# A change to a kernel

A Trainium2 kernel in raw Bass. Each change is traced through the code before it is run; then its result is given, and at the end why.

## The inputs

From the reference program:

~~~python
kernel_name = 'mk_adaln_d1_jaxref_r2_60d3a0'
~~~

The reference program's inputs, by name, type and shape:

~~~text
L0_attn_hidden_states: float32 [1, 8192, 512]
L0_attn_Wq: float32 [512, 512]
L0_attn_bq: float32 [512]
L0_attn_Wk: float32 [512, 512]
L0_attn_bk: float32 [512]
L0_attn_Wv: float32 [512, 512]
L0_attn_bv: float32 [512]
L0_attn_Wo: float32 [512, 512]
L0_attn_bo: float32 [512]
L0_ffn_Wv: float32 [512, 512]
L0_ffn_bv: float32 [512]
L0_ffn_Wg: float32 [8, 512]
L0_ffn_bg: float32 [8]
L0_ffn_Wp: float32 [8, 8, 512]
L0_ffn_alpha: float32 []
L0_ffn_g_r: float32 [8]
L0_ffn_b_r: float32 [8]
L0_ffn_g_c: float32 [8]
L0_ffn_b_c: float32 [8]
L0_ffn_W1: float32 [8, 32, 512]
L0_ffn_b1: float32 [8, 32]
L0_ffn_W2: float32 [8, 512, 32]
L0_ffn_b2: float32 [8, 512]
L0_c: float32 [1, 512]
L0_wmod: float32 [512, 3072]
~~~

## The kernel

This version passes the check below. Parts that the changes do not touch are left out, as marked.

~~~python
from contextlib import ExitStack
import concourse.bass as bass
from concourse import mybir
ALU = mybir.AluOpType
ACT = mybir.ActivationFunctionType
AX = mybir.AxisListType
F32 = mybir.dt.float32
F32R = mybir.dt.float32r
P = 128
D = 512
KB = D // P
HEADS = 16
# ... lines 13 to 16 left out
HID = E * INNER
# ... lines 18 to 32 left out
def f32(ap):
    return ap.bitcast(F32)
def wait_count(eng, sem, n):
    if not isinstance(n, int) or n > 0:
        eng.wait_ge(sem, n)
# ... lines 38 to 40 left out
def sweep_pairs(step, first, last):
    for j in range(first, last + 1):
        step(j)
def prep_job(i, n):
    return [j for j in PREP.get(i, [])[n:n + 1] if j]
def live(t, tiles):
    return not isinstance(t, int) or 0 <= t < tiles
# ... lines 48 to 55 left out
def build(nc, x, Wq, bq, Wk, bk, Wv, bv, Wo, bo, fWv, fbv, Wg, bg, Wp, alpha, g_r, b_r, g_c, b_c,
          W1, b1, W2, b2, c, wmod, out):
    T = x.shape[1] // P
    assert T % 2 == 0 and T > PREP_STEPS
    J = T // 2
# ... lines 61 to 68 left out
    with ctx:
        def sb(name, shape, dt=F32, stack=ctx):
            return stack.enter_context(nc.sbuf_tensor(name, shape, dt))
        def sem(name):
            return ctx.enter_context(nc.semaphore(name))
        ps = ctx.enter_context(nc.psum_tensor("ps", [P, 8, D], F32))
        ident = sb("ident", [P, P])
# ... lines 76 to 102 left out
        xn = sb("xn", [P, 2, D])
# ... lines 104 to 197 left out
        aw = sb("aw", [P, 2, HID], F32, late)
        ws = sb("ws", [P, P], F32, late)
        aT_hi = sb("aT_hi", [P, 2, 2 * P], F32R, late)
        wT_hi = sb("wT_hi", [P, P], F32R, late)
        aT_lo = sb("aT_lo", [P, 2, 2 * P], F32R, late)
# ... lines 203 to 288 left out
        qz_done = sem("qz_done")
        xb_done = sem("xb_done")
# ... lines 291 to 316 left out
        aw_done = sem("aw_done")
# ... lines 318 to 323 left out
        x2T_psum = sem("x2T_psum")
        x2T_turned = sem("x2T_turned")
        x2_out = [sem("x2_out0"), sem("x2_out1")]
        x2_back = [sem("x2_back0"), sem("x2_back1")]
        x2Th_done = sem("x2Th_done")
        x2Tl_done = sem("x2Tl_done")
# ... lines 330 to 335 left out
        aT_psum = sem("aT_psum")
        aTh_done = sem("aTh_done")
        aTl_done = sem("aTl_done")
        y_v_done = sem("y_v_done")
        y_psum = sem("y_psum")
# ... lines 341 to 344 left out
        def x1_of(j, h):
            return x1[:, (j % 3 * 2 + h) * D:(j % 3 * 2 + h + 1) * D]
        bank_xT = ps[:, 4, :]
        bank_k, bank_q = ps[:, 6, :], ps[:, 7, :]
        bank_qaT, bank_x2T = ps[:, 4, :], ps[:, 5, :]
        def bank_y(h):
# ... lines 351 to 358 stand in the diff
            return ps[:, 3 + 4 * h, 0:C]
        JOBS = ["sa", "bk"]
        BANK = {"sa": 0, "bk": 2}
        K_BANK, Q_BANK = (5, 6, 7, 2), (3, 5, 7, 4)
        for step_jobs in PREP.values():
# ... lines 364 to 375 left out
        def bank(j):
            return ps[:, BANK[j], :]
        def bank_free(eng, j):
# ... lines 379 to 381 left out
            elif before:
# ... lines 383 to 400 left out
        def quarters(row):
            return row.rearrange("p (j i d) -> p i j d", i=KB, j=KB)
        def natural(row):
            return row.rearrange("p (i j d) -> p i j d", i=KB, j=KB)
        def moved(row, t):
            return quarters(row) if t < 2 else row
        def kept(row, t):
            return natural(row) if t < 2 else row
        block = ctx.enter_context(nc.Block())
        @block.sync
        def _(sp):
# ... lines 412 to 414 left out
            def quarter_load(raw, src, i, signal):
                sp.dma_start(raw[quarter(i), :].rearrange("p (g f) -> p g f", f=P),
                             src[:, i * P:(i + 1) * P].rearrange("(g t) f -> t g f", t=DH)).then_inc(signal, 16)
            def row_load(row, src, signal):
                sp.dma_start(row, src.rearrange("(a n) -> a n", a=1).to_broadcast([P, row.shape[1]])).then_inc(signal, 16)
# ... lines 420 to 426 left out
            def loads(i):
# ... lines 428 to 433 left out
                if i == T - 2:
                    sp.wait_ge(xn_done, T)
                    bx_load(0)
# ... lines 437 to 439 left out
                    q_load(0)
                    q_load(1)
                if i == 3:
                    sp.wait_ge(rows_cleared, 2)
                    for n, src in enumerate((bv, fbv)):
                        for q in range(KB):
                            sp.dma_start(col_in[DH * q:DH * q + 1, n, :],
                                         src.rearrange("(a n) -> a n", a=1)[:, q * P:(q + 1) * P]).then_inc(rows_in, 16)
                    for row, src in ((bo_ga, bo), (fbv_row, fbv)):
                        row_load(row[:], src, rows_in)
# ... lines 450 to 462 left out
                if i == 16:
                    sp.dma_start(bcat[:, 0:HID], b1.rearrange("(a e) i -> a (e i)", a=1).to_broadcast([P, HID])).then_inc(w2_in, 16)
                    row_load(bcat[:, HID + PV:C], bg, w2_in)
                    for n, src in enumerate((b_r, g_r, g_c, b_c)):
                        row_load(rt[:, n, :], src, w2_in)
# ... lines 468 to 482 left out
            def bx_load(j):
                sp.dma_start(xin[:], xt[pair_rows(j), :].rearrange("(h p) d -> p h d", p=P)).then_inc(bx_in, 16)
            def q_load(j):
                wait_count(sp, q_back, 64 * j)
                for i in range(KB):
                    sp.dma_start(q_of(j)[DH * i:DH * (i + 1), :].rearrange("p (n f) -> p n f", f=P),
                                 q_dram[pair_rows(j), i * P:(i + 1) * P].rearrange("(n t) f -> t n f", t=DH)).then_inc(q_back, 16)
            def step(i, s):
                if live(i + 2, T) and not (isinstance(i, int) and i < 0):
                    sp.wait_ge(xn_done, i + 3)
                    sp.dma_start(xn_dram[rows(i + 2), :], xn[:, s, :]).then_inc(xn_out[s], 16)
# ... lines 494 to 508 left out
            sp.wait_ge(xb_done, 1)
            bx_load(1)
            sp.wait_ge(qz_done, 1)
            q_load(2)
            sp.wait_ge(xb_done, 2)
# ... lines 514 to 519 stand in the diff
            def x2_store(j, h):
# ... lines 521 to 528 stand in the diff
            def result_store(j, h):
# ... lines 530 to 549 stand in the diff
        @block.gpsimd
        def _(pool):
            steps = [0]
            def link(ins):
                steps[0] += 1
                ins.then_inc(pool_step, 1)
                pool.wait_ge(pool_step, steps[0])
            link(nc.gpsimd.memset(ident[:], 0.0))
            nc.gpsimd.affine_select(out=ident[:], in_=ident[:], compare_op=ALU.not_equal, fill=1.0,
# ... lines 559 to 569 left out
            def step(i, s):
# ... lines 571 to 574 left out
                if live(i + 1, T):
                    pool.wait_ge(xnh_done, i + 2)
                    pool.wait_ge(xn_done, i + 2)
                    nc.gpsimd.tensor_tensor(moved(xn_lo[:, 1 - s, :], i + 1), kept(xn[:, 1 - s, :], i + 1),
                                            moved(f32(xn_hi[:, 1 - s, :]), i + 1), ALU.subtract).then_inc(xnl_done, 1)
# ... lines 580 to 583 left out
            def biased_x(j):
                pool.wait_ge(bx_in, 16 * (j + 1))
                wait_count(pool, x1_done, 2 * (j - 1))
                nc.gpsimd.tensor_tensor(xb[:, j % 2, :, :], xin[:], bo_ga[:].unsqueeze(1).to_broadcast([P, 2, D]),
                                        ALU.add).then_inc(xb_done, 1)
# ... lines 589 to 595 left out
            def queries_low(j):
                for h in range(2):
                    pool.wait_ge(qTh_done, 2 * j + h + 1)
                    nc.gpsimd.tensor_tensor(qT_lo[:, h, :], qTf[:, h, :], f32(qT_hi[:, h, :]), ALU.subtract).then_inc(qTl_done, 1)
            def probe_norms(j):
                pool.wait_ge(c2_done, j + 1)
                wait_count(pool, cc_done, j)
                nc.gpsimd.tensor_tensor(cn[:].rearrange("p h e -> p (h e)"), c2[:].rearrange("p h e -> p (h e)"),
                                        half[:], ALU.pow).then_inc(cn_done, 1)
# ... lines 605 to 610 left out
            def router_scale(j):
                pool.wait_ge(rve_done, j + 1)
                wait_count(pool, s2_done, j)
                nc.gpsimd.tensor_tensor(rrs[:].rearrange("p h k -> p (h k)"), rve[:], neg_half[:, 0:4],
                                        ALU.pow).then_inc(rrs_done, 1)
# ... lines 616 to 624 left out
            nc.gpsimd.memset(ws[:], 0.0).then_inc(b_cleared, 1)
            q_times_ks(1)
            biased_x(1)
            queries_low(0)
            row_scale(0)
            q_times_ks(2)
            biased_x(2)
            row_scale(1)
# ... lines 633 to 652 stand in the diff
                    biased_x(j + 1)
            sweep_pairs(step_b, 3, J)
        @block.scalar
        def _(act):
            act.wait_ge(c_in, 16)
            nc.scalar.activation(c_col[:, 1, :], c_col[:, 0, :], ACT.Exp, scale=-1.0).then_inc(c_exp, 1)
            def hi_scaled(j, dst, col):
                act.wait_ge(prep_psum, JOB[j] + 1)
                nc.scalar.activation(dst, bank(j)[:, 0:dst.shape[1]], ACT.Copy, scale=col).then_inc(prep_hi, 1)
            def hi_tmp(j, dst):
                act.wait_ge(prep_tmp, TMP[j] + 1)
                nc.scalar.copy(dst, wtmp[:, TMP[j] % 2, :]).then_inc(prep_hi, 1)
            def prepare(i, n):
                for j in prep_job(i, n):
                    b = int(j[-1]) if j[-1].isdigit() else 0
                    if j in ("ga", "gb"):
                        act.wait_ge(prep_psum, JOB[j] + 1)
                        nc.scalar.copy(wtmp[:, 1, :], bank(j)).then_inc(prep_taken, 1)
                    elif j[:2] == "fv":
                        hi_tmp(j, v_hi[:, b, :])
                    elif j[:2] == "w2":
                        hi_tmp(j, w2_hi[:, b, :])
                    elif j[0] == "u":
                        hi_scaled(j, c_hi[:, b, :], cb1_col[:, b:b + 1])
                    elif j == "bc":
                        act.wait_ge(w2_in, 16 * SMALL_LOADS)
                        nc.scalar.activation(al[:, 1:2], al[:, 0:1], ACT.Exp, scale=-1.0).then_inc(al_exp, 1)
            def xT_high(i, s):
# ... lines 681 to 683 left out
                nc.scalar.copy(xT_hi[:, 1 - s, :], bank_xT).then_inc(xTh_done, 1)
            def xn_high(i, s):
# ... lines 686 to 688 left out
                nc.scalar.copy(moved(xn_hi[:, s, :], i), kept(xn[:, s, :], i)).then_inc(xnh_done, 1)
            def evacuate(banks, turn, b, raw_turned, done):
                act.wait_ge(raw_turned, b + 1)
                nc.scalar.copy(turn[b], ps[:, banks[b], :]).then_inc(done, 1)
# ... lines 693 to 711 left out
            for n in range(2):
                nc.scalar.copy(wtmp[:, n, :], ps[:, n, :]).then_inc(rows_kept, 1)
            def step(i, s):
# ... lines 715 to 719 left out
                if live(i, T):
# ... lines 721 to 730 left out
                    nc.scalar.copy(k_hi[:, s, :], kf[:, s, :]).then_inc(kh_done, 1)
                if live(i + 1, T):
                    xn_high(i + 1, 1 - s)
                prepare(i, 1)
# ... lines 735 to 744 stand in the diff
                t = 2 * j + h
                act.wait_ge(qT_done, j + 1)
                wait_count(act, o_psum, t - 1)
                wait_count(act, qTl_done, t - 1)
                nc.scalar.copy(qT_hi[:, h, :], qTf[:, h, :]).then_inc(qTh_done, 1)
            def den_plus_eps(j):
# ... lines 751 to 764 stand in the diff
                nc.scalar.activation(sq[:], zf[:, :, HID:HID + PV], ACT.Square, scale=PD ** -0.5).then_inc(sq_done, 1)
                wait_count(act, hz_done, j)
                nc.scalar.activation(th[:], zf[:, :, 0:HID], ACT.Tanh, scale=0.5).then_inc(th_done, 1)
            def exponentials(j):
                act.wait_ge(sm_done, j + 1)
                wait_count(act, wn_done, j)
                nc.scalar.activation(ex[:], sm[:], ACT.Exp).then_inc(ex_done, 1)
            def deviations(j, h):
                t = 2 * j + h
                act.wait_ge(x1_done, t + 1)
# ... lines 775 to 784 stand in the diff
            def variances_eps(j):
                act.wait_ge(sq_sum_done, 2 * j + 2)
                wait_count(act, brstd_done, j)
# ... lines 788 to 794 stand in the diff
            act.wait_ge(weights_ready, 1)
            for b in (1, 3):
                act.wait_ge(m_block, b + 1)
                nc.scalar.activation(quarters(mt[b]), natural(ps[:, b, :]), ACT.Copy,
                                     scale=ca4_col[:, b:b + 1]).then_inc(mt_act, 1)
            den_plus_eps(0)
            qT_high(0, 0)
            qT_high(0, 1)
            for b in range(KB):
                act.wait_ge(prep_psum, JOB[f"g{b}"] + 1)
                nc.scalar.copy(g_hi[:, b, :], bank(f"g{b}")).then_inc(prep_hi, 1)
            den_plus_eps(1)
            qT_high(1, 0)
# ... lines 808 to 810 left out
            qT_high(1, 1)
            normalised(0, 0)
            normalised(0, 1)
            x2T_high(0, 0)
            deviations(1, 0)
            x2T_high(0, 1)
# ... lines 817 to 820 left out
            den_plus_eps(2)
            normalised(1, 1)
            functions(0)
            x2T_high(1, 0)
            qT_high(2, 0)
            qT_high(2, 1)
# ... lines 827 to 870 stand in the diff
            def link(ins):
                steps[0] += 1
                ins.then_inc(dve_step, 1)
                dve.wait_ge(dve_step, steps[0])
# ... lines 875 to 887 left out
            def normed(i, s):
# ... lines 889 to 895 left out
                dst, src = (xn[:, s, :], xin[:, s, :]) if i < 2 else (quarters(xn[:, s, :]), natural(xin[:, s, :]))
                nc.vector.tensor_scalar(dst, src, mv[:, s, 0:1], rstd[:, s:s + 1],
                                        ALU.subtract, ALU.mult).then_inc(xn_done, 1)
# ... lines 899 to 903 left out
            def xT_low(i, s):
                dve.wait_ge(xTh_done, i + 1)
                wait_count(dve, q_psum, i - 1)
                nc.vector.tensor_tensor(xT_lo[:, s, :], bank_xT, f32(xT_hi[:, s, :]), ALU.subtract).then_inc(xTl_done, 1)
# ... lines 908 to 920 left out
            def accumulate(acc, src, col, first):
                if accs[0]:
                    dve.wait_ge(acc_step, accs[0])
                if first:
                    ins = nc.vector.tensor_scalar(acc, src, col, None, ALU.mult)
                else:
                    ins = nc.vector.scalar_tensor_tensor(out=acc, in0=src, scalar=col, in1=acc, op0=ALU.mult, op1=ALU.add)
# ... lines 928 to 930 left out
            def low(j, src, col, hi, lo):
                dve.wait_ge(prep_hi, HI[j] + 1)
                return nc.vector.scalar_tensor_tensor(out=lo, in0=src, scalar=col, in1=f32(hi),
                                                      op0=ALU.mult, op1=ALU.subtract)
# ... lines 935 to 945 left out
            for n in (0, 1):
# ... lines 947 to 950 left out
                for i in range(KB):
                    last = nc.vector.transpose(groups(mod_turn[quarter(i), n, :]),
                                               natural(ps[quarter(i), n, :])[:, :, i, :])
# ... lines 954 to 981 left out
            def gate(j, v):
# ... lines 983 to 985 left out
                link(nc.vector.tensor_scalar(sign, sign, 1.0, None, ALU.subtract))
# ... lines 987 to 1003 left out
            def tmp_low(j, lo, hi):
                dve.wait_ge(prep_tmp, TMP[j] + 1)
                dve.wait_ge(prep_hi, HI[j] + 1)
                return nc.vector.tensor_tensor(lo, wtmp[:, TMP[j] % 2, :], f32(hi), ALU.subtract)
            LOGITS = slice(HID + PV, C)
            def prepare(i, n):
                for j in prep_job(i, n):
                    b = int(j[-1]) if j[-1].isdigit() else 0
                    if j[0] == "v":
                        dve.wait_ge(v_in, 16 * KB)
                        nc.vector.transpose(quarters(wvT[:, b, :]),
# ... lines 1015 to 1019 left out
                    if j[:3] == "cat":
# ... lines 1021 to 1026 left out
                        nc.vector.tensor_scalar(catT[:, b, LOGITS], catT[:, b, LOGITS], small[:, 1:2], None,
                                                ALU.subtract).then_inc(cat_done, 1)
# ... lines 1029 to 1049 left out
                    elif j == "bv":
                        taken_by(nc.vector.tensor_tensor(bvp_col[:], bank(j)[:, 0:KB], bv_col, ALU.add), j)
                    elif j == "sb":
                        nc.vector.tensor_copy(sb_col[:], bank(j)[:, 0:KB])
                        taken_by(nc.vector.tensor_scalar(cb1_col[:], bank(j)[:, KB:2 * KB], 1.0, None, ALU.add), j)
                    elif j[:2] == "fv":
                        tmp_low(j, v_lo[:, b, :], v_hi[:, b, :])
                        accumulate(acc_fv[:], bank(j), sb_col[:, b:b + 1], b == 0)
                    elif j[0] == "u":
                        low(j, bank(j)[:, 0:C], cb1_col[:, b:b + 1], c_hi[:, b, :], c_lo[:, b, :])
                        accumulate(acc_c[:], bank(j)[:, 0:C], sb_col[:, b:b + 1], False)
                    elif j == "bc":
# ... lines 1062 to 1065 left out
                        link(nc.vector.tensor_scalar(bcat[:, LOGITS], bcat[:, LOGITS], small[:, 1:2], None, ALU.subtract))
                        taken_by(nc.vector.tensor_tensor(bf_row[:], bank(j)[:, 0:C], bcat[:], ALU.add), j)
                    elif j == "bfv":
                        taken_by(nc.vector.tensor_tensor(b2raw[:], bank(j), b2raw[:], ALU.add), j)
                        link(nc.vector.tensor_tensor(b2raw[:], b2raw[:], gb, ALU.mult))
                        for h in range(2):
# ... lines 1072 to 1074 left out
                            link(nc.vector.tensor_tensor(b2st[lo, h, :], b2raw[lo, :], f32(b2st[lo, h, :]), ALU.subtract))
# ... lines 1076 to 1107 left out
            def step(i, s):
# ... lines 1109 to 1134 left out
                if live(i, T):
# ... lines 1136 to 1144 left out
                    nc.vector.tensor_tensor(k_lo[:, s, :], kf[:, s, :], f32(k_hi[:, s, :]), ALU.subtract).then_inc(kl_done, 1)
# ... lines 1146 to 1158 left out
            def denominators(j):
                dve.wait_ge(qks_done, j + 1)
                wait_count(dve, deneps_done, j)
                nc.vector.tensor_reduce(den[:].rearrange("p h n -> p (h n)"), qks[:].rearrange("p h (n d) -> p (h n) d", d=DH),
                                        AX.X, ALU.add).then_inc(den_done, 1)
            def inverses(j):
                dve.wait_ge(deneps_done, j + 1)
                wait_count(dve, qz_done, j)
                nc.vector.reciprocal(zr[:], den_eps[:]).then_inc(zr_done, 1)
            def scaled_q(j):
                dve.wait_ge(zr_done, j + 1)
                wait_count(dve, qT_done, j)
                nc.vector.tensor_tensor(
                    qz[:].rearrange("p h (n d) -> p (h n) d", d=DH),
                    q_of(j).rearrange("p (n d) -> p n d", d=DH),
                    zr[:].rearrange("p h n -> p (h n)").unsqueeze(2).to_broadcast([P, 2 * HEADS, DH]),
                    ALU.mult).then_inc(qz_done, 1)
            def residual(j, h):
                t = 2 * j + h
                dve.wait_ge(o_psum, t + 1)
                dve.wait_ge(xb_done, j + 1)
                wait_count(dve, neg_mean_done, t - 1)
                nc.vector.scalar_tensor_tensor(out=x1_of(j, h), in0=bank_o(h), scalar=1.0, in1=xb[:, j % 2, h, :],
                                               op0=ALU.mult, op1=ALU.add,
                                               accum_out=row_sum[:, h:h + 1]).then_inc(x1_done, 1)
            def x2T_low(j, h):
                t = 2 * j + h
# ... lines 1186 to 1193 stand in the diff
                t = 2 * j + h
                dve.wait_ge(qTh_done, t + 1)
                nc.vector.tensor_tensor(qT_lo[:, h, :], qTf[:, h, :], f32(qT_hi[:, h, :]), ALU.subtract).then_inc(qTl_done, 1)
            def turned_q(j):
                dve.wait_ge(qz_done, j + 1)
# ... lines 1199 to 1209 stand in the diff
                wait_count(dve, th_done, j)
                nc.vector.tensor_tensor(zf[:, h, 0:C], bank_f(h), bf_row[:], ALU.add).then_inc(zf_done, 1)
            def probes(j):
                dve.wait_ge(sq_done, j + 1)
                wait_count(dve, cn_done, j)
                nc.vector.tensor_reduce(c2[:].rearrange("p h e -> p (h e)"), sq[:].rearrange("p h (e q) -> p (h e) q", q=PD),
                                        AX.X, ALU.add).then_inc(c2_done, 1)
            def finished(j, h):
                t = 2 * j + h
                dve.wait_ge(y_psum, t + 1)
                if isinstance(j, int) and j == 0:
                    dve.wait_ge(q_out[h], landed(T - 2 + h, h))
                wait_count(dve, stored[h], 16 * j)
                nc.vector.tensor_tensor(out_t[:, h, :], bank_v(j, h),
                                        x1_of(j, h), ALU.add).then_inc(fin_done, 1)
# ... lines 1225 to 1228 left out
            def variances(j):
                dve.wait_ge(cn_done, j + 1)
                nc.vector.tensor_reduce(csum[:], cn[:], AX.X, ALU.add).then_inc(csum_done, 1)
                dve.wait_ge(csum_done, j + 1)
                nc.vector.scalar_tensor_tensor(out=zf[:, :, C:C + E], in0=over(csum[:], [P, 2, E]), scalar=-1.0 / E,
                                               in1=cn[:], op0=ALU.mult, op1=ALU.add).then_inc(cc_done, 1)
                dve.wait_ge(cc_done, j + 1)
                rc = zf[:, :, HID + PV:C + E]
                nc.vector.tensor_tensor(rsq[:].rearrange("p h k e -> p h (k e)"), rc, rc, ALU.mult).then_inc(rsq_done, 1)
                nc.vector.tensor_tensor(rcg[:].rearrange("p h k e -> p h (k e)"), rc,
                                        g_rows.unsqueeze(1).to_broadcast([P, 2, 2 * E]), ALU.mult).then_inc(rcg_done, 1)
                dve.wait_ge(rsq_done, j + 1)
                nc.vector.tensor_reduce(rvar[:], rsq[:].rearrange("p h k e -> p (h k) e"), AX.X, ALU.add).then_inc(rvar_done, 1)
                dve.wait_ge(rvar_done, j + 1)
                nc.vector.tensor_scalar(rve[:], rvar[:], 1.0 / E, EPS, ALU.mult, ALU.add).then_inc(rve_done, 1)
            def scores(j):
                dve.wait_ge(rrs_done, j + 1)
                dve.wait_ge(rcg_done, j + 1)
                nc.vector.tensor_tensor(s2[:], rcg[:], rrs[:].unsqueeze(3).to_broadcast([P, 2, 2, E]),
                                        ALU.mult).then_inc(s2_done, 1)
                dve.wait_ge(s2_done, j + 1)
                nc.vector.tensor_tensor(s3[:], s2[:, :, 0, :], s2[:, :, 1, :], ALU.add).then_inc(s3_done, 1)
                dve.wait_ge(s3_done, j + 1)
                nc.vector.tensor_tensor(sx[:, :, 0:E], s3[:], bias_row.unsqueeze(1).to_broadcast([P, 2, E]),
                                        ALU.add).then_inc(sx_done, 1)
                dve.wait_ge(sx_done, j + 1)
                for h in range(2):
                    nc.vector.max(m8[:, h, :], sx[:, h, 0:E]).then_inc(m8_done, 1)
                dve.wait_ge(m8_done, 2 * j + 2)
                nc.vector.tensor_copy(top[:, :, 0:2], m8[:, :, 0:2]).then_inc(top_done, 1)
                nc.vector.tensor_tensor(sm[:], sx[:, :, 0:E], over(m8[:, :, 0], [P, 2, E]), ALU.subtract).then_inc(sm_done, 1)
                dve.wait_ge(top_done, j + 1)
                for h in range(2):
                    nc.vector.match_replace(marked[:, h, 0:14], top[:, h, :], sx[:, h, 0:14], TAKEN).then_inc(marked_done, 1)
            def weights(j):
                dve.wait_ge(ex_done, j + 1)
                dve.wait_ge(marked_done, 2 * j + 2)
                nc.vector.scalar_tensor_tensor(out=wn[:], in0=marked[:, :, 0:E], scalar=TAKEN, in1=ex[:],
                                               op0=ALU.is_equal, op1=ALU.mult).then_inc(wn_done, 1)
                dve.wait_ge(wn_done, j + 1)
                nc.vector.tensor_reduce(wsum[:], wn[:], AX.X, ALU.add).then_inc(wsum_done, 1)
                dve.wait_ge(wsum_done, j + 1)
                nc.vector.reciprocal(winv[:], wsum[:]).then_inc(winv_done, 1)
                dve.wait_ge(winv_done, j + 1)
                nc.vector.tensor_tensor(wt[:], wn[:], over(winv[:], [P, 2, E]), ALU.mult).then_inc(wt_done, 1)
                dve.wait_ge(wt_done, j + 1)
                dve.wait_ge(hz_done, j + 1)
                wait_count(dve, aT_psum, 2 * j)
                ws_pair = ws[:].rearrange("p (h r e) -> p h r e", h=2, r=2)
                nc.vector.tensor_copy(ws_pair[:, :, :, 0:E].bitcast(F32R),
                                      wt[:].unsqueeze(2).to_broadcast([P, 2, 2, E])).then_inc(wth_done, 1)
                nc.vector.tensor_tensor(
                    aw[:].rearrange("p h (e i) -> p h e i", i=INNER),
                    hz[:].rearrange("p h (e i) -> p h e i", i=INNER),
                    wt[:].unsqueeze(3).to_broadcast([P, 2, E, INNER]), ALU.mult)
                dve.wait_ge(wth_done, j + 1)
                nc.vector.tensor_tensor(ws_pair[:, :, 0, E:2 * E], wt[:], ws_pair[:, :, 0, 0:E],
                                        ALU.subtract).then_inc(aw_done, 1)
            def scaled_moment(b):
                dve.wait_ge(m_block, b + 1)
                nc.vector.tensor_scalar(quarters(mt[b]), natural(ps[:, b, :]), ca4_col[:, b:b + 1], None,
# ... lines 1290 to 1299 left out
            denominators(0)
            inverses(0)
            full("kv")
            dve.wait_ge(kv_cleared, 1)
            for i in range(KB):
                last = nc.vector.tensor_tensor(kvm[quarter(i), :, quarter(i)],
# ... lines 1306 to 1308 left out
            scaled_q(0)
            turned_q(0)
            denominators(1)
            for b in range(KB):
                j = f"g{b}"
                dve.wait_ge(prep_hi, HI[j] + 1)
                nc.vector.tensor_tensor(g_lo[:, b, :], bank(j), f32(g_hi[:, b, :]), ALU.subtract).then_inc(prep_taken, 1)
            inverses(1)
            scaled_q(1)
            turned_q(1)
            residual(0, 0)
            residual(0, 1)
            qT_low(1, 0)
            q_biased(T - 1, 1)
            qT_low(1, 1)
            residual(1, 0)
            x2T_low(0, 0)
            residual(1, 1)
            x2T_low(0, 1)
            denominators(2)
            biased(0, 0)
            biased(0, 1)
            inverses(2)
            scaled_q(2)
            probes(0)
            gated(0)
            turned_q(2)
            x2T_low(1, 0)
            qT_low(2, 0)
# ... lines 1338 to 1399 stand in the diff
        def _(pe):
            pe.wait_ge(dve_const, 1)
            pe.wait_ge(pool_const, 1)
            def three(dst, parts, start, stop, low_ready=None, n_low=0, taken=None, between=None):
                for n, (ah, al_, bh, bl) in enumerate(parts):
                    if taken is not None:
                        pe.wait_ge(prep_taken, TAKE[taken[n]] + 1)
                    nc.tensor.matmul(dst, ah, bh, start=start and n == 0, stop=False)
                    nc.tensor.matmul(dst, ah, bl, start=False, stop=False)
                if between is not None:
                    between()
                if low_ready is not None:
                    pe.wait_ge(low_ready, n_low)
                for n, (ah, al_, bh, bl) in enumerate(parts):
                    last = nc.tensor.matmul(dst, al_, bh, start=False, stop=stop and n == len(parts) - 1)
                return last
            def transposes(j, raw, fb):
                bank_free(pe, j)
                for n in range(KB):
                    last = nc.tensor.transpose(natural(bank(j))[:, :, n, :], raw[:, n, fb * P:(fb + 1) * P], ident[:])
# ... lines 1420 to 1423 left out
            def warm_up(bank, n):
                for _ in range(n):
                    nc.tensor.matmul(ps[:, bank, 0:P], ones[:], ones[:], start=True, stop=True)
# ... lines 1427 to 1434 left out
            def turn_x(t, s):
                pe.wait_ge(xn_done, t + 1)
                wait_count(pe, xTl_done, t)
                for b in range(KB):
                    last = nc.tensor.transpose(bank_xT[:, b * P:(b + 1) * P], xn[:, s, b * P:(b + 1) * P], ident[:])
                last.then_inc(xTb_done, 1)
            def turn_weight(raw, b, bank_of, done):
                for n in range(KB):
                    last = nc.tensor.transpose(ps[:, bank_of[b], n * P:(n + 1) * P], raw[:, n, b * P:(b + 1) * P], ident[:])
                last.then_inc(done, 1)
            def bias_rows(j, turn):
                bank_free(pe, j)
                for b in range(KB):
                    last = nc.tensor.matmul(bank(j), sa1_col[:, b:b + 1].to_broadcast([P, P]), turn[b],
# ... lines 1449 to 1455 left out
            for b in range(KB):
                pe.wait_ge(wma_in[b], 16)
                last = nc.tensor.matmul(ps[:, 0, :], c_col[:, 2, b:b + 1].to_broadcast([P, P]), wm_in[:, 0, b, :],
# ... lines 1459 to 1461 left out
            nc.tensor.matmul(ps[:, 1, :], ones[:], mod1[:], start=True, stop=True).then_inc(prep_psum, 1)
# ... lines 1463 to 1471 left out
            def prepare(i, n):
                for j in prep_job(i, n):
# ... lines 1474 to 1479 left out
                    elif j in SUMS:
                        pe.wait_ge(mod2_done, KB * (SUMS[j] + 1))
                        sum_rows(j, mod2[:, SUMS[j], :])
                    elif j == "bv":
# ... lines 1484 to 1486 left out
                    elif j == "sb":
# ... lines 1488 to 1491 left out
                    elif j[:2] == "fv":
                        pe.wait_ge(fv_in, 16 * KB)
                        transposes(j, raw_fv, b)
                    elif j[0] == "u":
# ... lines 1496 to 1501 left out
                    elif j == "bc":
                        pe.wait_ge(acc_step, SUMMED["u3"] + 1)
                        sum_rows(j, acc_c[:])
                    elif j == "bfv":
# ... lines 1506 to 1527 left out
            def moment(i, s):
# ... lines 1529 to 1534 left out
                for b in range(KB):
                    blk = slice(b * P, (b + 1) * P)
                    last = three(ps[:, b, :], [(xn_hi[:, s, blk], xn_lo[:, s, blk], k_hi[:, s, :], k_lo[:, s, :])],
# ... lines 1538 to 1563 left out
            def out_product(j, h, between=None):
                t = 2 * j + h
                pe.wait_ge(qTh_done, t + 1)
                wait_count(pe, x1_done, t - 1)
                three(bank_o(h), [(qT_hi[:, h, b * P:(b + 1) * P], qT_lo[:, h, b * P:(b + 1) * P],
                                g_hi[:, b, :], g_lo[:, b, :]) for b in range(KB)], True, True,
                      qTl_done, t + 1, ["g0", "g1", "g2", "g3"] if t == 0 else None, between).then_inc(o_psum, 1)
            def x2_blocks(h):
                return [(xT_hi[:, h, b * P:(b + 1) * P], xT_lo[:, h, b * P:(b + 1) * P]) for b in range(KB)]
            def fused_product(j, h):
                t = 2 * j + h
                pe.wait_ge(x2Th_done, t + 1)
                wait_count(pe, zf_done, t - 1)
                three(bank_f(h), [(*a, c_hi[:, b, :], c_lo[:, b, :]) for b, a in enumerate(x2_blocks(h))],
                      True, True, x2Tl_done, t + 1).then_inc(f_psum, 1)
            def value_product(j, h):
                t = 2 * j + h
                if j == J - 1:
                    pe.wait_ge(x1_done, t + 1)
                else:
                    wait_count(pe, fin_done, t - 1)
                three(bank_v(j, h), [(*a, v_hi[:, b, :], v_lo[:, b, :]) for b, a in enumerate(x2_blocks(h))],
# ... lines 1586 to 1615 stand in the diff
            out_product(1, 0)
            out_product(1, 1, lambda: turn_x2(0, 0))
            turn_x2(0, 1)
            pe.wait_ge(zq_done, T)
            fused_product(0, 0)
            fused_product(0, 1)
            value_product(0, 0)
# ... lines 1623 to 1653 stand in the diff
        "L0_attn_bv", "L0_attn_Wo", "L0_attn_bo", "L0_ffn_Wv", "L0_ffn_bv", "L0_ffn_Wg", "L0_ffn_bg",
        "L0_ffn_Wp", "L0_ffn_alpha", "L0_ffn_g_r", "L0_ffn_b_r", "L0_ffn_g_c", "L0_ffn_b_c", "L0_ffn_W1",
        "L0_ffn_b1", "L0_ffn_W2", "L0_ffn_b2", "L0_c", "L0_wmod"]
def kernel(**inputs):
    import numpy as _np
# ... lines 1659 to 1674 left out
~~~

## The check

Each version is built for the chip and then run in the instruction-level simulator with its race detector on. The run must end, and the outputs must be finite and agree with the reference within bounds. A version can fail by a data race, a semaphore race, a deadlock, NaN or inf, wrong values, a read of memory that it has not written, or a refusal by the build. The simulator fills memory that was never written with NaN and refuses most reads of bytes that still belong to an earlier tile.

## Change 1, to the kernel above

~~~diff
--- before.py
+++ after.py
@@ -351,8 +351,10 @@
             return ps[:, h, :]
         def bank_v(j, h):
             return bank_o(h) if j == J - 1 else bank_y(h)
-        def bank_h(j, h):
-            return bank_x2T if (j, h) == (J - 1, 1) else bank_qaT
+        FIRST_TURNED, LAST_TURNED = 3, J - 2
+        two_aT = ps[:, 4:6, 0:2 * P]
+        def by_pe(j):
+            return j < FIRST_TURNED or j > LAST_TURNED
         def bank_o(h):
             return ps[:, 2 + 4 * h, :]
         def bank_f(h):
@@ -514,6 +516,10 @@
             bx_load(2)
             sp.wait_ge(qz_done, 2)
             q_load(3)
+            sp.wait_ge(qz_done, 3)
+            q_load(4)
+            sp.wait_ge(xb_done, 3)
+            bx_load(3)
             q_store(T - 1, 1)
             sp.wait_ge(q_out[0], landed(T - 2, 0))
             sp.wait_ge(q_out[1], landed(T - 1, 1))
@@ -521,8 +527,8 @@
                 sp.wait_ge(x2_done, 2 * j + h + 1)
                 sp.dma_start(x2_dram[rows(2 * j + h), :], xn[:, h, :]).then_inc(x2_out[h], 16)
             def x2_load(j, h):
-                sp.wait_ge(x2_out[h], 16 * (j - 1))
-                wait_count(sp, x2T_turned, 2 * (j - 3) + h + 1)
+                sp.wait_ge(x2_out[h], 16 * (j - 2))
+                wait_count(sp, x2T_turned, 2 * (j - 4) + h + 1)
                 for i in range(KB):
                     sp.dma_start(x2q[DH * i:DH * (i + 1), h, :].rearrange("p (g f) -> p g f", f=P),
                                  x2_dram[rows(2 * j + h), i * P:(i + 1) * P].rearrange("(g t) f -> t g f", t=DH)).then_inc(x2_back[h], 16)
@@ -530,20 +536,21 @@
                 sp.wait_ge(fin_done, 2 * j + h + 1)
                 sp.dma_start(ot[rows(2 * j + h), :], out_t[:, h, :]).then_inc(stored[h], 16)
             def step_b(j):
-                if live(j + 2, J):
-                    sp.wait_ge(qz_done, j + 1)
-                    q_load(j + 2)
-                if live(j + 1, J):
+                if live(j + 3, J):
+                    sp.wait_ge(qz_done, j + 2)
+                    q_load(j + 3)
+                if j > 2 and live(j + 1, J):
                     sp.wait_ge(xb_done, j + 1)
                     bx_load(j + 1)
-                for h in range(2):
-                    if live(j, J):
+                if live(j, J) and not by_pe(j):
+                    for h in range(2):
                         x2_store(j, h)
-                for h in range(2):
-                    if live(j, J):
                         x2_load(j, h)
-                    if live(j - 2, J):
                         result_store(j - 2, h)
+                else:
+                    for h in range(2):
+                        if live(j - 2, J):
+                            result_store(j - 2, h)
             sweep_pairs(step_b, 2, J + 1)
             sp.wait_ge(stored[0], landed(T - 2, 0))
             sp.wait_ge(stored[1], landed(T - 1, 1))
@@ -633,20 +640,21 @@
             q_times_ks(3)
             probe_norms(0)
             router_scale(0)
-            probe_norms(1)
+            pool.wait_ge(aw_done, 1)
             q_times_ks(4)
             row_scale(2)
+            probe_norms(1)
+            router_scale(1)
             biased_x(3)
-            router_scale(1)
             queries_low(3)
             def step_b(j):
                 if live(j + 2, J):
-                    pool.wait_ge(qz_done, j + 2)
+                    pool.wait_ge(aw_done, j - 1)
                     q_times_ks(j + 2)
+                if live(j + 1, J):
+                    queries_low(j + 1)
                 if live(j, J):
                     row_scale(j)
-                if live(j + 1, J):
-                    queries_low(j + 1)
                 probe_norms(j - 1)
                 router_scale(j - 1)
                 if live(j + 1, J):
@@ -735,10 +743,12 @@
             sweep_tiles(step, 0, T - 1)
             def x2T_high(j, h):
                 t = 2 * j + h
-                if j < 2:
+                if j < FIRST_TURNED:
                     act.wait_ge(x2T_psum, t + 1)
+                elif by_pe(j):
+                    act.wait_ge(x2T_psum, 2 * FIRST_TURNED + h + 1)
                 else:
-                    act.wait_ge(x2T_turned, t - 3)
+                    act.wait_ge(x2T_turned, 2 * (j - FIRST_TURNED) + h + 1)
                 wait_count(act, y_v_done, t - 1)
                 nc.scalar.copy(xT_hi[:, h, :], bank_x2T).then_inc(x2Th_done, 1)
             def qT_high(j, h):
@@ -751,14 +761,11 @@
                 act.wait_ge(den_done, j + 1)
                 wait_count(act, zr_done, j)
                 nc.scalar.activation(den_eps[:], den[:], ACT.Copy, bias=1e-6).then_inc(deneps_done, 1)
-            def aT_high(j, h):
-                t = 2 * j + h
-                act.wait_ge(aT_psum, t + 1)
-                wait_count(act, y_psum, t - 1)
-                if h == 0:
-                    wait_count(act, y_psum, t)
-                    nc.scalar.copy(wT_hi[:], bank_qaT[:, 2 * P:3 * P])
-                nc.scalar.copy(aT_hi[:, h, :], bank_h(j, h)[:, 0:2 * P]).then_inc(aTh_done, 1)
+            def aT_high(j):
+                act.wait_ge(aT_psum, j + 1)
+                wait_count(act, y_psum, 2 * j)
+                nc.scalar.copy(wT_hi[:], bank_qaT[:, 2 * P:3 * P])
+                nc.scalar.copy(aT_hi[:], two_aT).then_inc(aTh_done, 1)
             def functions(j):
                 act.wait_ge(zf_done, 2 * j + 2)
                 wait_count(act, c2_done, j)
@@ -775,10 +782,10 @@
                 wait_count(act, shift_done, j)
                 nc.scalar.activation(neg_mean[:, h:h + 1], row_sum[:, h:h + 1], ACT.Copy,
                                      scale=-1.0 / D).then_inc(neg_mean_done, 1)
-                if j < 3:
+                if j <= FIRST_TURNED:
                     wait_count(act, x2T_psum, t - 1)
                 else:
-                    act.wait_ge(x2_out[h], 16 * (j - 2))
+                    act.wait_ge(x2_out[h], 16 * (j - FIRST_TURNED))
                 act.wait_ge(neg_mean_done, t + 1)
                 nc.scalar.activation(xn[:, h, :], x1_of(j, h), ACT.Square, bias=neg_mean[:, h:h + 1],
                                      accum_out=sq_sum[:, h:h + 1]).then_inc(sq_sum_done, 1)
@@ -788,7 +795,7 @@
                 nc.scalar.activation(veps[:], sq_sum[:], ACT.Copy, bias=EPS, scale=1.0 / D).then_inc(bveps_done, 1)
             def normalised(j, h):
                 act.wait_ge(shift_done, j + 1)
-                dst, src = (xn[:, h, :], x1_of(j, h)) if j < 2 else (quarters(xn[:, h, :]), natural(x1_of(j, h)))
+                dst, src = (xn[:, h, :], x1_of(j, h)) if by_pe(j) else (quarters(xn[:, h, :]), natural(x1_of(j, h)))
                 nc.scalar.activation(dst, src, ACT.Identity, bias=shift[:, h:h + 1],
                                      scale=rstd[:, h:h + 1]).then_inc(x2_done, 1)
             q_exponential(T - 2, 0)
@@ -827,44 +834,45 @@
             x2T_high(1, 1)
             exponentials(0)
             den_plus_eps(3)
-            aT_high(0, 0)
-            functions(1)
             deviations(2, 0)
-            aT_high(0, 1)
+            aT_high(0)
             deviations(2, 1)
             variances_eps(2)
+            functions(1)
             normalised(2, 0)
             normalised(2, 1)
+            x2T_high(2, 0)
             qT_high(3, 0)
             qT_high(3, 1)
             den_plus_eps(4)
-            x2T_high(2, 0)
+            exponentials(1)
+            x2T_high(2, 1)
             def step_b(j):
-                x2T_high(j - 1, 1)
-                exponentials(j - 2)
+                if j > 3 and live(j + 1, J):
+                    qT_high(j + 1, 0)
                 if live(j, J):
                     deviations(j, 0)
-                aT_high(j - 2, 0)
+                if j > 3:
+                    x2T_high(j - 1, 1)
+                if j == 3:
+                    qT_high(4, 0)
+                if live(j + 1, J):
+                    qT_high(j + 1, 1)
                 if live(j, J):
                     deviations(j, 1)
                     variances_eps(j)
-                aT_high(j - 2, 1)
-                if live(j + 1, J):
-                    qT_high(j + 1, 0)
-                    qT_high(j + 1, 1)
+                aT_high(j - 2)
+                if live(j + 2, J):
+                    den_plus_eps(j + 2)
+                functions(j - 1)
                 if live(j, J):
                     normalised(j, 0)
-                functions(j - 1)
-                if live(j, J):
                     normalised(j, 1)
-                if live(j + 2, J):
-                    den_plus_eps(j + 2)
                 if live(j, J):
                     x2T_high(j, 0)
+                exponentials(j - 1)
             sweep_pairs(step_b, 3, J)
-            exponentials(J - 1)
-            aT_high(J - 1, 0)
-            aT_high(J - 1, 1)
+            aT_high(J - 1)
         @block.vector
         def _(dve):
             steps = [0]
@@ -1186,8 +1194,9 @@
                 dve.wait_ge(x2Th_done, t + 1)
                 nc.vector.tensor_tensor(xT_lo[:, h, :], bank_x2T, f32(xT_hi[:, h, :]), ALU.subtract).then_inc(x2Tl_done, 1)
             def turned_x2(j, h):
-                dve.wait_ge(x2_back[h], 64 * (j - 1))
+                dve.wait_ge(x2_back[h], 64 * (j - 2))
                 dve.wait_ge(x2Tl_done, 2 * j + h)
+                dve.wait_ge(aTl_done, j - 1)
                 nc.vector.transpose(bank_x2T.rearrange("p (j g t) -> p g j t", j=KB, g=KB),
                                     x2q[:, h, :].rearrange("p (g j f) -> p g j f", g=KB, j=KB)).then_inc(x2T_turned, 1)
             def qT_low(j, h):
@@ -1199,11 +1208,9 @@
                 wait_count(dve, qTl_done, 2 * j)
                 nc.vector.transpose(qTf[:].rearrange("p h (j g t) -> p h g j t", j=KB, g=KB),
                                     qz[:].rearrange("p h (g j f) -> p h g j f", g=KB, j=KB)).then_inc(qT_done, 1)
-            def aT_low(j, h):
-                t = 2 * j + h
-                dve.wait_ge(aTh_done, t + 1)
-                nc.vector.tensor_tensor(aT_lo[:, h, :], bank_h(j, h)[:, 0:2 * P], f32(aT_hi[:, h, :]),
-                                        ALU.subtract).then_inc(aTl_done, 1)
+            def aT_low(j):
+                dve.wait_ge(aTh_done, j + 1)
+                nc.vector.tensor_tensor(aT_lo[:], two_aT, f32(aT_hi[:]), ALU.subtract).then_inc(aTl_done, 1)
             def biased(j, h):
                 t = 2 * j + h
                 dve.wait_ge(f_psum, t + 1)
@@ -1338,62 +1345,66 @@
             dve.wait_ge(b_cleared, 3)
             variances(0)
             x2T_low(1, 1)
+            qT_low(2, 1)
+            scores(0)
+            weights(0)
             q_feature(T - 1, 1)
-            scores(0)
+            residual(2, 0)
             denominators(3)
-            weights(0)
-            qT_low(2, 1)
+            inverses(3)
+            residual(2, 1)
             biased(1, 0)
+            aT_low(0)
             biased(1, 1)
-            aT_low(0, 0)
-            inverses(3)
-            scaled_q(3)
             probes(1)
             gated(1)
-            residual(2, 0)
+            finished(0, 0)
+            scaled_q(3)
+            finished(0, 1)
             turned_q(3)
-            residual(2, 1)
-            aT_low(0, 1)
-            finished(0, 0)
+            variances(1)
+            x2T_low(2, 0)
             denominators(4)
-            finished(0, 1)
-            variances(1)
-            turned_x2(2, 0)
-            x2T_low(2, 0)
-            turned_x2(2, 1)
             scores(1)
+            weights(1)
+            inverses(4)
+            x2T_low(2, 1)
             def step_b(j):
-                x2T_low(j - 1, 1)
-                weights(j - 2)
                 if live(j, J):
                     residual(j, 0)
-                if live(j + 1, J):
-                    inverses(j + 1)
-                    scaled_q(j + 1)
+                if j == 3:
+                    scaled_q(4)
+                    turned_q(4)
+                elif not by_pe(j - 1):
+                    turned_x2(j - 1, 1)
                 if live(j, J):
                     residual(j, 1)
-                aT_low(j - 2, 0)
-                if live(j + 1, J):
-                    turned_q(j + 1)
+                if j > 3:
+                    x2T_low(j - 1, 1)
+                if live(j + 2, J):
+                    denominators(j + 2)
                 biased(j - 1, 0)
-                aT_low(j - 2, 1)
+                aT_low(j - 2)
+                if live(j + 2, J):
+                    inverses(j + 2)
                 biased(j - 1, 1)
                 probes(j - 1)
                 gated(j - 1)
                 finished(j - 2, 0)
                 if live(j + 2, J):
-                    denominators(j + 2)
+                    scaled_q(j + 2)
                 finished(j - 2, 1)
                 variances(j - 1)
+                if live(j + 2, J):
+                    turned_q(j + 2)
+                if live(j, J) and not by_pe(j):
+                    turned_x2(j, 0)
                 if live(j, J):
-                    turned_x2(j, 0)
                     x2T_low(j, 0)
-                    turned_x2(j, 1)
                 scores(j - 1)
+                weights(j - 1)
             sweep_pairs(step_b, 3, J)
-            weights(J - 1)
-            aT_low(J - 1, 0)
-            aT_low(J - 1, 1)
+            aT_low(J - 1)
             finished(J - 1, 0)
             finished(J - 1, 1)
         @block.tensor
@@ -1586,30 +1597,28 @@
                       True, False).then_inc(y_v_done, 1)
             def expert_product(j, h):
                 t = 2 * j + h
-                pe.wait_ge(aTh_done, t + 1)
+                pe.wait_ge(aTh_done, j + 1)
                 nc.tensor.matmul(bank_v(j, h), wT_hi[:], b2st[:, h, :], start=False, stop=False)
                 three(bank_v(j, h), [(aT_hi[:, h, b * P:(b + 1) * P], aT_lo[:, h, b * P:(b + 1) * P],
                                    w2_hi[:, b, :], w2_lo[:, b, :]) for b in range(2)], False, True,
-                      aTl_done, t + 1).then_inc(y_psum, 1)
+                      aTl_done, j + 1).then_inc(y_psum, 1)
             def turn(dst, src, n):
                 for b in range(n):
                     blk = slice(b * P, (b + 1) * P)
                     last = nc.tensor.transpose(dst[:, blk], src[:, blk], ident[:])
                 return last
-            def turn_hidden(j, h):
-                t = 2 * j + h
+            def turn_hidden(j):
                 pe.wait_ge(aw_done, j + 1)
-                if bank_h(j, h) is bank_qaT:
-                    wait_count(pe, aTl_done, t)
-                else:
-                    pe.wait_ge(x2Tl_done, t + 1)
-                if h == 0:
-                    nc.tensor.transpose(bank_qaT[:, 2 * P:3 * P], ws[:], ident[:])
-                turn(bank_h(j, h), aw[:, h, :], 2).then_inc(aT_psum, 1)
+                wait_count(pe, aTl_done, j)
+                pe.wait_ge(x2Tl_done, min(2 * j + 4, T))
+                nc.tensor.transpose(bank_qaT[:, 2 * P:3 * P], ws[:], ident[:])
+                turn(bank_qaT, aw[:, 0, :], 2)
+                turn(bank_x2T, aw[:, 1, :], 2).then_inc(aT_psum, 1)
             def turn_x2(j, h):
                 t = 2 * j + h
                 pe.wait_ge(x2_done, t + 1)
                 wait_count(pe, x2Tl_done, t)
+                wait_count(pe, aTl_done, j - 1)
                 turn(bank_x2T, xn[:, h, :], KB).then_inc(x2T_psum, 1)
             out_product(0, 0)
             out_product(0, 1)
@@ -1623,31 +1632,30 @@
             turn_x2(1, 0)
             value_product(0, 1)
             turn_x2(1, 1)
-            fused_product(1, 0)
-            fused_product(1, 1)
-            out_product(2, 0)
-            turn_hidden(0, 0)
-            out_product(2, 1)
-            turn_hidden(0, 1)
-            expert_product(0, 0)
-            expert_product(0, 1)
-            value_product(1, 0)
-            value_product(1, 1)
             def step_b(j):
                 if live(j, J):
                     out_product(j, 0)
                     out_product(j, 1)
-                turn_hidden(j - 2, 0)
                 fused_product(j - 1, 0)
-                turn_hidden(j - 2, 1)
+                turn_hidden(j - 2)
                 fused_product(j - 1, 1)
                 expert_product(j - 2, 0)
                 expert_product(j - 2, 1)
                 value_product(j - 1, 0)
+                if live(j, J) and by_pe(j):
+                    turn_x2(j, 0)
                 value_product(j - 1, 1)
-            sweep_pairs(step_b, 3, J)
-            turn_hidden(J - 1, 0)
-            turn_hidden(J - 1, 1)
+                if live(j, J) and by_pe(j):
+                    turn_x2(j, 1)
+            sweep_pairs(step_b, 2, J - 1)
+            fused_product(J - 1, 0)
+            fused_product(J - 1, 1)
+            turn_hidden(J - 2)
+            value_product(J - 1, 0)
+            expert_product(J - 2, 0)
+            expert_product(J - 2, 1)
+            value_product(J - 1, 1)
+            turn_hidden(J - 1)
             expert_product(J - 1, 0)
             expert_product(J - 1, 1)
 _INS = ["L0_attn_hidden_states", "L0_attn_Wq", "L0_attn_bq", "L0_attn_Wk", "L0_attn_bk", "L0_attn_Wv",
~~~

### Trace

**Step 1. Diff inventory, in order.**
- Bank helpers: `bank_h` goes. `FIRST_TURNED`, `LAST_TURNED`, `two_aT = ps[:, 4:6, 0:2 * P]` (banks 4 and 5) and `by_pe` arrive.
- Sync: `q_load(4)` and `bx_load(3)` are hoisted. `x2_load` counts are rebased. `step_b` loads q three pairs ahead.
- Pool: `aw_done` waits replace a `qz_done` wait, and calls are reordered.
- Scalar: `x2T_high` and `normalised` are rebased on `by_pe`, `deviations` on `FIRST_TURNED`. `aT_high` runs once per pair, and `aTh_done` counts once per pair.
- Vector: `turned_x2` is rebased with an added `aTl_done` wait. `aT_low` is per pair, and the sequence is reordered with `weights(j)` one pair earlier.
- Tensor: `expert_product` waits on `j + 1`. `turn_hidden` is per pair with one `aT_psum` increment. `turn_x2` gains an `aTl_done` wait. The loop is 2..J-1 with a new tail.

**Step 2. Does bank 5 hold both x2T and aT without overlap?**
`turn_hidden(0)` waits `x2Tl_done` 4, so x2T of pairs 0 and 1 has been consumed. `turn_x2(2, 0)` waits `aTl_done` 1, which means aT_low(0) is done, and that follows `aTh_done` 1. For a middle pair j=5, `turned_x2(5, 0)` waits `aTl_done` 4 (pair 3 consumed) and `x2Tl_done` 10. `turn_hidden(4)` waits `x2Tl_done` 12, so it comes after x2T of pair 5. At the end, min(2(J-1)+4, T) is T. Those lines order every change of ownership of bank 5.

**Step 3. Do the turn counters match?**
`x2T_psum` counts pairs 0, 1, 2 (six increments), then J-1 (7 and 8). `x2T_high(J-1, h)` waits 2*3+h+1 = 7 or 8. `x2T_turned` starts at pair 3, and the wait 2*(j-3)+h+1 is 1 or 2 there. Both agree.

**Step 4. Does the DRAM round trip still count right?**
The first stored pair is 3. `x2_load(3, h)` waits `x2_out[h]` 16*1, one store. `turned_x2(3, h)` waits `x2_back[h]` 64, four DMAs of 16. `x2_load(4, h)` waits `x2T_turned` h+1, so x2q of pair 3 has been read. Rewriting `xn` in `deviations(4, h)` waits `x2_out[h]` 16; in `deviations(3, h)` it waits `x2T_psum` 5+h, which is turn_x2(2, h). At J-1 the wait is 16*(J-4), and pairs 3..J-2 give J-4 stores. These are closed.

**Step 5. Are new operands legal?**
`two_aT` is [128, 2, 256] fp32 in PSUM, read by ScalarE and VectorE. `aT_hi` and `aT_lo` are [P, 2, 2*P], the same shape. VectorE takes one PSUM input and one SBUF input, within the rule the Trainium skill's PSUM page gives of at most one PSUM tensor input. Legal.

**Step 6. Does x1's three-pair ring hold?**
`residual(3, 0)` reuses pair 0's slots, last read by `finished(0, h)`, which stands in the Vector prelude before `step_b(3)`. In general, `finished(j-3)` is in step j-1. The program order is kept; what orders the overwrite after those reads is `residual`'s wait on `o_psum`, which PE signals behind its own `qTh_done` and `fin_done` waits.

**Step 7. Who else waits on the semaphores whose rate changed?**
`aTh_done`, `aTl_done` and `aT_psum` fell from two increments per pair to one. The printed waits on `aTh_done` are `aT_low` and `expert_product`, both now j+1. Those on `aTl_done` are `expert_product` (j+1), `turn_hidden` (j), `turn_x2` (j-1) and `turned_x2` (j-1), all per pair. For `aT_psum`, `aT_high` waits j+1. One more user stands in `weights`: `wait_count(dve, aT_psum, 2 * j)`. No hunk covers it: it lies between the hunks at old lines 1199-1209 and 1338, and their headers keep the offset at +7 (1345-1338), so nothing changed there. That wait still asks for two increments per pair.

**Step 8. Can weights(1) be satisfied?**
`weights(0)` asks for 0, and `wait_count` skips it. It makes `aw_done` 1. PE in `step_b(2)` runs `turn_hidden(0)`, which gives `aT_psum` 1. In the Vector prelude, `weights(1)` now follows `scores(1)` and waits `aT_psum` >= 2. The second increment can only come from `turn_hidden(1)`, in PE's `step_b(3)`, whose first line is `pe.wait_ge(aw_done, j + 1)`, i.e. 2. `aw_done` 2 is incremented only by the last instruction of `weights(1)`, below its `aT_psum` wait. Vector waits on PE and PE waits on Vector.

**Step 9. Might another increment rescue it?**
In the passing version `aT_high` waited t+1 and `weights` 2j, which fits two increments per pair from `turn_hidden` alone. A further increment would have let those waits pass early. The new `aT_high` at j+1 assumes one per pair too. Nothing printed adds one.

**Step 10. Is that point reached, or is there an earlier stop?**
- `weights(0)` needs `exponentials(0)`, which precedes `den_plus_eps(3)` on Scalar.
- `aT_high(0)` follows `deviations(2, 0)`, fed by `residual(2, 0)`. `turn_hidden(0)` follows `fused_product(1, 0)`.
- `biased(1, 1)` after `aT_low(0)` matches `fused_product(1, 1)` after `turn_hidden(0)`.
- `probes(1)` needs `functions(1)`, after `variances_eps(2)`. `finished(0, h)` needs expert_product(0, h).
- `exponentials(1)` follows `den_plus_eps(4)`, whose `denominators(4)` precedes `scores(1)`.

The printed order leads to `weights(1)`.

**Step 11. Remaining places.**
Sync's hoisted `q_load(4)` waits `qz_done` 3, from `scaled_q(2)`, which is early. The body of `q_times_ks` is left out, so its own waits cannot be judged. `bank_v` at J-1 waits `x1_done`, which frees `bank_o`.

**Step 12. Weighing.**
The bank sharing and rebased counts hold on the printed lines. The stale `2 * j` in `weights` closes a cycle at j=1 on every schedule. No race was found ahead of it. The forecast is a deadlock between the Vector and Tensor queues at pair 1.

Verdict before the run: it deadlocks (chance of passing: 3 in 100).

### Result

The version deadlocked.

~~~text
DeadlockException: Deadlock detected!
simulate(): machine quiescent with 8 timeline(s) still parked — deadlock:
  Core 0: DVE waits for PE, PE waits for DVE.
  Core 0: DVE is stuck at I-8513 (TensorCopy, kernel.py:1285): aT_psum (Sem242) is 1 and must be >= 2. PE I-14496 (Matmult, kernel.py:1608) would add 1, but comes 5 instructions after I-14491, where PE is stuck; 30 more instructions would add to it.
  Core 0: PE is stuck at I-14491 (EventSemaphore, just before kernel.py:1614): aw_done (Sem221) is 1 and must be >= 2. DVE I-8516 (TensorTensor, kernel.py:1292) would add 1, but comes 2 instructions after I-8513, where DVE is stuck; 30 more instructions would add to it.
  Core 0: ACT is stuck at I-4523 (EventSemaphore, just before kernel.py:783): x1_done (Sem226) is 6 and must be >= 7. DVE I-8525 (TensorScalarPtr, kernel.py:1189) would add 1, but comes 7 instructions after I-8513, where DVE is stuck; 57 more instructions would add to it.
  Core 0: SP is stuck at I-923 (EventSemaphore, just before kernel.py:490): qz_done (Sem193) is 4 and must be >= 5. DVE I-8528 (TensorTensor, kernel.py:1179) would add 1, but comes 9 instructions after I-8513, where DVE is stuck; 27 more instructions would add to it.
  Core 0: PL is stuck at I-2299 (EventSemaphore, just before kernel.py:599): aw_done (Sem221) is 1 and must be >= 2. DVE I-8516 (TensorTensor, kernel.py:1292) would add 1, but comes 2 instructions after I-8513, where DVE is stuck; 30 more instructions would add to it.
~~~

## Trying a fix

Steps 7 and 8 found this fault. DVE stands at I-8513 with `aT_psum` 1, needing 2. PE stands at I-14491 with `aw_done` 1, needing 2. `wait_count(dve, aT_psum, 2 * j)` in `weights` must count one increment per pair, so `j`.

~~~diff
--- before.py
+++ after.py
@@ -1281,5 +1281,5 @@
                 dve.wait_ge(wt_done, j + 1)
                 dve.wait_ge(hz_done, j + 1)
-                wait_count(dve, aT_psum, 2 * j)
+                wait_count(dve, aT_psum, j)
                 ws_pair = ws[:].rearrange("p (h r e) -> p h r e", h=2, r=2)
                 nc.vector.tensor_copy(ws_pair[:, :, :, 0:E].bitcast(F32R),
~~~

With `j`, `weights(1)` waits for the single increment of `turn_hidden(0)`, whose last transpose comes after the reads of `ws` and both halves of `aw`, so the overwrite stays ordered. PE then gets `aw_done` 2. The stops of ACT, SP and Pool lie downstream of Vector. The printed order of later pairs shows no further cycle. The remaining risk is a race in later pairs that the deadlock hid, mostly in the left-out body of `q_times_ks`. Chance of passing: 88 in 100.

The patched version passed the check.

The pass confirms that `j` is the right count in `weights`, and no later stop or race appeared in the simulator; the patched version was not run on a chip. The patch cures the fault and gives up no part of the change: `weights(j)` still waits for the transposes of `turn_hidden(j - 1)`. The printed lines show no other stale count. The left-out body of `q_times_ks` stays unread, though it ran in the passing version.

## Why change 1 failed

A wait can be met only by an increment that is not itself queued behind that wait, on its own engine or through another one. That rule follows from the code and the message. Before the change, `turn_hidden(0, 0)` and `turn_hidden(0, 1)` each signalled, so the same `2 * j` was right. The Trainium skill's page on debugging hangs lists unsatisfiable semaphore waits as a cause, so a chip would hang too (not run).

The trace in hindsight. The forecast of a deadlock was right, by the real cause. Steps 7 and 8 decided it. The result settles steps 9 and 10: no unseen increment rescued the wait, and `weights(1)` was reached. Step 11 left `q_times_ks` unjudged because its body is left out. The patched version's pass fits steps 2 to 6, in the simulator only.

To carry over. When a change merges two per-half signals into one per-pair signal, list every wait on that semaphore, including those in functions the diff does not touch, and recompute each count as a formula that holds for every pair, starting with the first pair whose wait is above zero.
